# Two-layer tanh recurrence: start-up loads, PE warm-up, and a step loop widened to nearly every turn with its semaphore counts evened out

A Trainium2 kernel in raw Bass, reviewed for correctness before it was run.

## The reference

~~~python
import numpy as np
import jax
import jax.numpy as jnp
def _softmax(x, axis=-1):
    return jax.nn.softmax(x, axis=axis)
def _gelu(x):
    return jax.nn.gelu(x, approximate=True)
def _silu(x):
    return jax.nn.silu(x)
def _sigmoid(x):
    return jax.nn.sigmoid(x)
def _layernorm(x, axis=-1, eps=1e-05):
    m = jnp.mean(x, axis=axis, keepdims=True)
    v = jnp.var(x, axis=axis, keepdims=True)
    return (x - m) / jnp.sqrt(v + eps)
def _scatter_add(tgt, idx, src, axis=0):
    return tgt.at[idx].add(src)
def _segment_sum(src, seg, n):
    return jax.ops.segment_sum(src, seg, n)
kernel_name = 'mk_cond_resid_d2_seqx_r2_10ffca'
def setup_inputs(seed: int=0):
    np.random.seed(seed)
    _w = jnp.asarray
    def _rec_inputs():
        import jax
        import jax.numpy as jnp
        _rk = jax.random.key(seed)
        x = -7.109e-05 + 0.9999 * jax.random.normal(jax.random.fold_in(_rk, 1), (8, 1024, 512), jnp.float32)
        _lenS = 1024 - jax.random.randint(jax.random.fold_in(_rk, 7), (8,), 0, max(1, 1024 // 4) + 1, jnp.int32)
        _lenS2 = 1024 - jax.random.randint(jax.random.fold_in(_rk, 8), (8,), 0, max(1, 1024 // 4) + 1, jnp.int32)
        cond_1024 = -0.00356592 + 0.997978 * jax.random.normal(jax.random.fold_in(_rk, 11), (8, 512), jnp.float32)
        return (x, cond_1024)
    x, cond_1024 = _rec_inputs()
    def _L0_cond_setup():
        import jax, jax.numpy as jnp
        import numpy as np
        import math
        N, T, D, H = (128, 256, 512, 512)
        key = jax.random.key(seed)
        k1, k2, k3, k4 = jax.random.split(key, 4)
        x = jax.random.normal(k1, (N, T, D), dtype=jnp.float32)
        h0 = jax.random.normal(k2, (N, H), dtype=jnp.float32)
        Wx = jax.random.normal(k3, (D, H), dtype=jnp.float32) / math.sqrt(D)
        Wh = jax.random.normal(k4, (H, H), dtype=jnp.float32) / math.sqrt(H)
        b = jnp.zeros((H,), dtype=jnp.float32)
        return {'x': x, 'h0': h0, 'Wx': Wx, 'Wh': Wh, 'b': b}
    _L0_cond_all = _L0_cond_setup()
    _L0_cond_in = {k: v for k, v in _L0_cond_all.items() if k in ('Wx', 'Wh', 'b')}
    del _L0_cond_all
    def _L1_cond_setup():
        import jax, jax.numpy as jnp
        import numpy as np
        N, T, D, H = (128, 256, 512, 512)
        key = jax.random.key(seed)
        k1, k2, k3, k4 = jax.random.split(key, 4)
        x = jax.random.normal(k1, (N, T, D), dtype=jnp.float32)
        h0 = jax.random.normal(k2, (N, H), dtype=jnp.float32)
        Wx = jax.random.normal(k3, (D, H), dtype=jnp.float32) / np.sqrt(D)
        Wh = jax.random.normal(k4, (H, H), dtype=jnp.float32) / np.sqrt(H)
        b = jnp.zeros((H,), dtype=jnp.float32)
        return {'x': x, 'h0': h0, 'Wx': Wx, 'Wh': Wh, 'b': b}
    _L1_cond_all = _L1_cond_setup()
    _L1_cond_in = {k: v for k, v in _L1_cond_all.items() if k in ('Wx', 'Wh', 'b')}
    del _L1_cond_all
    return {'x': x, 'cond_1024': cond_1024, 'L0_cond_Wx': _L0_cond_in['Wx'], 'L0_cond_Wh': _L0_cond_in['Wh'], 'L0_cond_b': _L0_cond_in['b'], 'L1_cond_Wx': _L1_cond_in['Wx'], 'L1_cond_Wh': _L1_cond_in['Wh'], 'L1_cond_b': _L1_cond_in['b']}
def reference(x, cond_1024, L0_cond_Wx, L0_cond_Wh, L0_cond_b, L1_cond_Wx, L1_cond_Wh, L1_cond_b):
    import jax
    import jax.numpy as jnp
    def _L0_cond_ref(x, h0, Wx, Wh, b):
        import jax, jax.numpy as jnp
        import numpy as np
        import math
        N, T, D, H = (128, 256, 512, 512)
        xW = jnp.einsum('ntd,dh->nth', x, Wx) + b
        def step(h_prev, xw_t):
            h_next = jnp.tanh(h_prev @ Wh + xw_t)
            return (h_next, h_next)
        _, hs = jax.lax.scan(step, h0, jnp.swapaxes(xW, 0, 1))
        return jnp.swapaxes(hs, 0, 1)
    def _L1_cond_ref(x, h0, Wx, Wh, b):
        import jax, jax.numpy as jnp
        import numpy as np
        N, T, D, H = (128, 256, 512, 512)
        xW = jnp.einsum('ntd,dh->tnh', x, Wx) + b
        def step(h, xw_t):
            h_next = jnp.tanh(h @ Wh + xw_t)
            return (h_next, h_next)
        _, hs = jax.lax.scan(step, h0, xW)
        return jnp.swapaxes(hs, 0, 1)
    x = x + _L0_cond_ref(x, cond_1024, L0_cond_Wx, L0_cond_Wh, L0_cond_b)
    x = x + _L1_cond_ref(x, cond_1024, L1_cond_Wx, L1_cond_Wh, L1_cond_b)
    return x
_drawn_inputs = setup_inputs
def setup_inputs(seed=0):
    import zlib
    import numpy as np
    out = dict(_drawn_inputs(seed))
    spreads = {'L0_cond_b': (0.0, 0.1), 'L1_cond_b': (0.0, 0.1)}
    factors = {}
    for name, (base, spread) in spreads.items():
        noise = np.random.default_rng([zlib.crc32(name.encode()), seed]).standard_normal(out[name].shape)
        drawn = base * np.exp(spread * noise) if base else spread * noise
        out[name] = jnp.asarray(drawn.astype(out[name].dtype))
    for name, factor in factors.items():
        out[name] = (out[name] * factor).astype(out[name].dtype)
    return out
~~~

## The kernel before

This version passed the check below.

~~~python
from contextlib import ExitStack
import numpy as np
import concourse.bass as bass
from concourse import mybir
F32 = mybir.dt.float32
BF16 = mybir.dt.bfloat16
ALU = mybir.AluOpType
ACT = mybir.ActivationFunctionType
AX = mybir.AxisListType
P = 128
B, T, D = 8, 1024, 512
KC = D // P
KB = (2, 2)
PARTS = 3
QG = 4
S4 = 4
ROWS = S4 * B
COLS = KC * B
GRP = S4 * COLS
NG = T // S4
DMA = 16
RING = 8
HALF = 4 * (P + B)
LAG = RING
WARM = 6
PARTED = RING
FIRST = 2
AFTER = T // RING - 1
END = AFTER + 3
LAYERS = (0, 1)
def number(l, s):
    n = s - LAG * l
    return n if 0 <= n < T else None
ORDER = [(l, n) for s in range(T + LAG) for l in LAYERS if (n := number(l, s)) is not None]
STEP_AT = {step: i + 1 for i, step in enumerate(ORDER)}
PROJECT = (((0, 1), (0, 2)), ((0, 3), (1, 0)), ((1, 1), (1, 2)), ((1, 3), (0, 0)))
BLOCKS = ((0, 1, 2), (1, 0, 2), (2, 1, 3), (3, 1, 2))
LOWEST = (0, 0, 1, 1)
def build(nc, x, h_init, weights, out):
    ctx = ExitStack()
    with ctx:
        def sb(name, shape, dt=F32):
            return ctx.enter_context(nc.sbuf_tensor(name, shape, dt))
        def psum(name):
            return ctx.enter_context(nc.psum_tensor(name, [P, 512], F32))
        def sem(name):
            return ctx.enter_context(nc.semaphore(name))
        def upper(ap):
            return ap.bitcast(BF16).rearrange("p (n two) -> p n two", two=2)[:, :, 1]
        wx = [sb(f"wx{l}", [P, KC, D]) for l in LAYERS]
        wh = [sb(f"wh{l}", [P, KC, D]) for l in LAYERS]
        bias = [sb(f"bias{l}", [P, P]) for l in LAYERS]
        wh_rest = [sb(f"wh_rest{l}", [P, KB[l] * D]) for l in LAYERS]
        wh_part = [sb(f"wh_part{l}", [P, PARTS, KB[l] * D], BF16) for l in LAYERS]
        zeros = sb("zeros", [P, P], BF16)
        ones = sb("ones", [P, P])
        mask = sb("mask", [P, P])
        h_first = sb("h_first", [P, COLS])
        h = [sb(f"h{l}", [P, 2 * HALF + B]) for l in LAYERS]
        z = [[sb(f"z{l}_{i}", [P, COLS]) for i in range(2)] for l in LAYERS]
        zt = [[sb(f"zt{l}_{i}", [P, P]) for i in range(2)] for l in LAYERS]
        x_pe, x_dve, x_mid, x_out = ([sb(f"{name}{j}", [P, GRP]) for j in range(2)]
                                     for name in ("x_pe", "x_dve", "x_mid", "x_out"))
        ps_xw = [[psum(f"ps_xw{l}_{i}") for i in range(2)] for l in LAYERS]
        ps_rec = [[psum(f"ps_rec{l}_{i}") for i in range(2)] for l in LAYERS]
        s_wx0 = [sem(f"wx0_loaded{k}") for k in range(KC)]
        s_wx1 = sem("wx1_loaded")
        s_wh = [sem(f"wh_loaded{l}") for l in LAYERS]
        s_wrest = [sem(f"wh_rest{l}_made") for l in LAYERS]
        s_wpart = [sem(f"wh_part{l}_made") for l in LAYERS]
        s_bias = sem("bias_loaded")
        s_zeros = sem("zeros_made")
        s_ones = sem("ones_made")
        s_mask = sem("mask_made")
        s_marked = sem("banks_marked")
        s_clear = sem("cleared")
        s_first = sem("h_first_loaded")
        s_hinit = sem("h_first_placed")
        s_hrest = sem("h_first_rest")
        s_hsplit = sem("h_first_split")
        x_first = [sem(f"x_first{j}") for j in range(2)]
        s_seed = sem("first_banks_seeded")
        seed0_done = [sem(f"seed0_done{j}") for j in range(2)]
        proj_done = [sem(f"proj{l}_done") for l in LAYERS]
        begun = [sem(f"begun{l}") for l in LAYERS]
        rec_done = sem("rec_done")
        zt_done = [sem(f"zt{l}_done") for l in LAYERS]
        z_done = [sem(f"z{l}_done") for l in LAYERS]
        rest_done = [sem(f"rest{l}_done") for l in LAYERS]
        split_done = [[sem(f"split{l}_done{j}") for j in range(2)] for l in LAYERS]
        mid_done = sem("mid_done")
        out_done = sem("out_done")
        h_last = sem("h_last")
        x_pe_loaded = [sem(f"x_pe_loaded{j}") for j in range(2)]
        x_dve_loaded = [sem(f"x_dve_loaded{j}") for j in range(2)]
        out_free = [sem(f"out_free{j}") for j in range(2)]
        h_done = [sem(f"h_done{j}") for j in range(2)]
        def h_count(l, n):
            s = n + LAG * l
            steps = [(m, t) for t in range(s - s % S4, s + 1) for m in LAYERS
                     if number(m, t) is not None and (m, number(m, t)) != (0, T - 1)]
            return h_done[s // S4 % 2], steps.index((l, s)) + 1
        def is_split(l, n):
            return (n >= 0 if l else n >= PARTED - 1) and n < T - 1
        def split_count(l, n):
            s = n + LAG * l
            steps = [t for t in range(s - s % S4, s + 1) if is_split(l, t - LAG * l)]
            return split_done[l][s // S4 % 2], len(steps)
        block = ctx.enter_context(nc.Block())
        def window(n):
            w = n % RING
            return w // 4 * HALF + w % 4 * P + (32 if w % 4 == 3 else 0), B * ((n + 1) % 4)
        def h_step(l, n):
            at, _ = window(n)
            return h[l][:, at:at + P].rearrange("p (k r) -> p k r", r=ROWS)
        def h_of(l, n):
            off = window(n)[1]
            return h_step(l, n)[:, :, off:off + B]
        def h_bits(l, n):
            at, _ = window(n)
            return h[l][:, at:at + P].bitcast(BF16).rearrange("p (k r two) -> p k r two", r=ROWS, two=2)[:, :, :, 1]
        def h_cols(n, part):
            at = BLOCKS[(n + 1) % S4][part] * B
            return slice(at, at + B)
        def x_of(xs, n):
            return xs[n // S4 % 2][:, :].rearrange("p (k s b) -> p s k b", s=S4, b=B)[:, n % S4]
        @block.sync
        def _(sp):
            def load(xs, loaded, c):
                sp.dma_start(xs[c % 2][:, :], x[:, c, :]).then_inc(loaded[c % 2], DMA)
            sp.dma_start(x_pe[0][:, :], x[:, 0, :]).then_inc(x_first[0], DMA)
            for k in range(KC):
                sp.dma_start(wx[0][:, k, :], weights[0][0][:, k, :]).then_inc(s_wx0[k], DMA)
            sp.dma_start(x_pe[1][:, :], x[:, 1, :]).then_inc(x_first[1], DMA)
            load(x_dve, x_dve_loaded, 0)
            load(x_dve, x_dve_loaded, 1)
            sp.wait_ge(s_wh[0], DMA)
            sp.dma_start(wh[1][:, :, :], weights[1][1]).then_inc(s_wh[1], DMA)
            sp.dma_start(wx[1][:, :, :], weights[1][0]).then_inc(s_wx1, DMA)
            for c in range(1, NG + 4):
                if 2 <= c + 1 < NG:
                    sp.wait_ge(proj_done[0], c)
                    load(x_pe, x_pe_loaded, c + 1)
                if c >= 4:
                    sp.wait_ge(out_done, S4 * (c - 3))
                    sp.dma_start(out[:, c - 4, :], x_out[c % 2][:, :]).then_inc(out_free[c % 2], DMA)
                if 2 <= c < NG:
                    sp.wait_ge(mid_done, c - 1)
                    load(x_dve, x_dve_loaded, c)
            for e in out_free:
                sp.wait_ge(e, NG // 2 * DMA)
        @block.tensor
        def _(pe):
            def rows(bank, g):
                return bank[32 * g:32 * g + 32, 0:P]
            def project(l, c, k):
                src = (x_mid if l else x_pe)[c % 2][:, k * ROWS:(k + 1) * ROWS]
                for g in range(QG):
                    mm = pe.matmul(rows(ps_xw[l][c % 2], g), src, wx[l][:, k, g * P:(g + 1) * P], start=False,
                                   stop=False, skip_group_check=True, tile_position=(0, 32 * g))
                if k == KC - 1:
                    mm.then_inc(proj_done[l], 1)
            def recur(l, n):
                bank = ps_rec[l][n % 2]
                whole = range(KC) if l == 0 and n < PARTED else range(KB[l], KC)
                if n:
                    pe.wait_ge(*h_count(l, n - 1))
                else:
                    pe.wait_ge(s_wh[l], DMA)
                    pe.wait_ge(begun[l], 1)
                for k in whole:
                    for g in range(QG):
                        mm = pe.matmul(rows(bank, g), h_step(l, n - 1)[:, k, :], wh[l][:, k, g * P:(g + 1) * P],
                                       start=False, stop=k == KC - 1 and whole.start == 0, skip_group_check=True,
                                       tile_position=(0, 32 * g))
                if (l, n) in ((0, PARTED), (1, 0)):
                    pe.wait_ge(s_wpart[l], PARTS)
                if is_split(l, n - 1):
                    pe.wait_ge(*split_count(l, n - 1))
                elif l and not n:
                    pe.wait_ge(s_hsplit, 1)
                for k in range(whole.start):
                    for i in range(PARTS):
                        for g in range(QG):
                            at = k * D + g * P
                            mm = pe.matmul(rows(bank, g), h_bits(l, n - 1)[:, k, :], wh_part[l][:, i, at:at + P],
                                           start=False, stop=k == whole.start - 1 and i == PARTS - 1,
                                           skip_group_check=True, tile_position=(0, 32 * g))
                mm.then_inc(rec_done, 1)
            def projection(s, half):
                l, k = PROJECT[s % S4][half]
                c = (s - 5) // S4 if l else (s + 1) // S4 + 1
                if 0 <= c < NG:
                    if k == 0 and l == 0:
                        pe.wait_ge(seed0_done[c % 2], 1)
                    if k == 0 and (l, c) == (1, 0):
                        pe.wait_ge(s_wx1, DMA)
                        pe.wait_ge(mid_done, 1)
                    project(l, c, k)
            def turn(r):
                for s in range(RING * r, RING * (r + 1)):
                    for l in LAYERS:
                        if (n := number(l, s)) is not None:
                            recur(l, n)
                        projection(s, l)
            pe.wait_ge(s_zeros, 1)
            for i in range(WARM):
                for bank in (*ps_xw[0], *ps_xw[1], *ps_rec[0], *ps_rec[1]):
                    for g in range(QG):
                        mm = pe.matmul(rows(bank, g), zeros[:, 0:ROWS], zeros[:, :], start=True, stop=False,
                                       skip_group_check=True, tile_position=(0, 32 * g))
            mm.then_inc(s_marked, 1)
            pe.wait_ge(x_first[0], DMA)
            pe.wait_ge(s_seed, 1)
            for k in range(KC):
                pe.wait_ge(s_wx0[k], DMA)
                project(0, 0, k)
            pe.wait_ge(x_first[1], DMA)
            pe.wait_ge(s_seed, 4)
            project(0, 1, 0)
            pe.wait_ge(s_hinit, 2)
            for r in range(FIRST):
                turn(r)
            with pe.Fori(0, AFTER - FIRST, 1):
                turn(FIRST)
            for r in range(AFTER, END):
                turn(r)
        @block.scalar
        def _(act):
            def seed(l, c):
                return act.activation(ps_xw[l][c % 2][:, 0:P], bias[l][:, :], ACT.Copy)
            def begin(l, n):
                c, t = n // S4, n % S4
                if t == 0:
                    act.wait_ge(proj_done[l], c + 1)
                act.activation(ps_rec[l][n % 2][:, 0:P], ps_xw[l][c % 2][:, 0:P], ACT.Copy,
                               scale=mask[:, 32 * t:32 * t + 1]).then_inc(begun[l], 1)
            def tanh(l, n):
                act.wait_ge(z_done[l], n + 1)
                act.activation(h_of(l, n), z[l][n % 2][:, :].rearrange("p (k b) -> p k b", k=KC), ACT.Tanh).then_inc(
                    h_last if (l, n) == (0, T - 1) else h_count(l, n)[0], 1)
            def slot(s):
                last = None
                for l in LAYERS:
                    if (m := number(l, s - 1)) is not None and (l, m) != (0, T - 1):
                        last = (l, m)
                for l in LAYERS:
                    if (n := number(l, s)) is not None:
                        tanh(l, n)
                    if l == 1 and s % S4 == 0 and s:
                        done, count = h_count(*last)
                        act.sem_inc(done, -count)
                    if l == 0 and s % S4 == 1 and 2 <= (c := (s + 7) // S4) < NG:
                        act.wait_ge(x_pe_loaded[c % 2], DMA * (c // 2))
                    if l == 0 and s % S4 == 0 and 2 <= (c := s // S4) <= NG:
                        act.wait_ge(mid_done, c)
                    if (n := number(l, s + 2)) is not None and n >= 2:
                        begin(l, n)
                    elif l == 1 and s + 2 == LAG + 1:
                        begin(l, 0)
                        begin(l, 1)
                    if l == 0 and s % S4 == 1 and 2 <= (c := (s + 7) // S4) < NG:
                        act.wait_ge(begun[0], S4 * (c - 1))
                        seed(0, c).then_inc(seed0_done[c % 2], 1)
                    if l == 0 and s % S4 == 1 and 2 <= (c := (s + 3) // S4) < NG:
                        act.sem_inc(seed0_done[c % 2], -1)
                    if l == 1 and s % S4 == 3 and 2 <= (c := s // S4) < NG:
                        act.wait_ge(begun[1], S4 * (c - 1))
                        seed(1, c)
            for l in LAYERS:
                act.dma_start(bias[l][:, :], weights[l][2]).then_inc(s_bias, DMA)
            act.dma_start(wh[0][:, :, :], weights[0][1]).then_inc(s_wh[0], DMA)
            act.wait_ge(s_marked, 1)
            act.wait_ge(s_bias, 2 * DMA)
            for l, c in ((0, 0), (0, 1), (1, 0), (1, 1)):
                seed(l, c).then_inc(s_seed, 1)
            act.wait_ge(s_mask, 1)
            begin(0, 0)
            begin(0, 1)
            for s in range(T + LAG):
                slot(s)
        @block.gpsimd
        def _(pool):
            pool.dma_start(h_first[:, :], h_init).then_inc(s_first, DMA)
            for l in LAYERS:
                pool.memset(h[l][:, :], 0.0).then_inc(s_clear, 1)
            for l in LAYERS:
                pool.wait_ge(s_wh[l], DMA)
                full, rest = wh[l][:, 0:KB[l], :].rearrange("p k d -> p (k d)"), wh_rest[l][:, :]
                pool.tensor_tensor(rest, full, upper(full), ALU.subtract).then_inc(s_wrest[l], 1)
                pool.tensor_copy(wh_part[l][:, 0, :], upper(full)).then_inc(s_wpart[l], 1)
                pool.wait_ge(s_wrest[l], 1)
                pool.tensor_copy(wh_part[l][:, 1, :], upper(rest)).then_inc(s_wpart[l], 1)
                pool.tensor_tensor(wh_part[l][:, 2, :], rest, upper(rest), ALU.subtract).then_inc(s_wpart[l], 1)
        @block.vector
        def _(dve):
            def turn(l, n):
                dve.wait_ge(rec_done, STEP_AT[l, n])
                dve.transpose(zt[l][n % 2][:, :], ps_rec[l][n % 2][:, 0:P]).then_inc(zt_done[l], 1)
            def total(l, n):
                at = LOWEST[n % S4] * B
                dve.wait_ge(zt_done[l], n + 1)
                dve.tensor_reduce(z[l][n % 2][:, :].rearrange("p (k b) -> p k b", k=KC),
                                  zt[l][n % 2][:, :].rearrange("p (k r) -> p k r", r=ROWS)[
                                      :, :, at:at + PARTS * B].rearrange("p k (i b) -> p k b i", b=B),
                                  AX.X, ALU.add).then_inc(z_done[l], 1)
            def rest(l, n, part):
                step, to, of, tiles = h_step(l, n), h_cols(n, part), h_cols(n, part - 1), slice(0, KB[l])
                return dve.tensor_tensor(step[:, tiles, to], step[:, tiles, of], h_bits(l, n)[:, tiles, of],
                                         ALU.subtract)
            def rest_first(l, n):
                if is_split(l, n):
                    dve.wait_ge(*h_count(l, n))
                    rest(l, n, 1).then_inc(rest_done[l], 1)
            def rest_second(l, n):
                if is_split(l, n):
                    dve.wait_ge(rest_done[l], n + 1 if l else n + 2 - PARTED)
                    rest(l, n, 2).then_inc(split_count(l, n)[0], 1)
            def lower(l, n):
                if (n + LAG * l) % S4 == 0 and is_split(l, n - 1):
                    done, count = split_count(l, n - 1)
                    dve.sem_inc(done, -count)
            def sum_mid(n):
                c, t = n // S4, n % S4
                if n >= 2 * S4:
                    dve.wait_ge(out_done, n - 2 * S4 + 1)
                if n == T - 1:
                    dve.wait_ge(h_last, 1)
                add = dve.tensor_tensor(x_of(x_mid, n), x_of(x_dve, n), h_of(0, n), ALU.add)
                if t == S4 - 1:
                    add.then_inc(mid_done, 1)
            def sum_out(n):
                c, t = n // S4, n % S4
                if t == 0 and c >= 2:
                    dve.wait_ge(out_free[c % 2], DMA * (c // 2))
                if n == T - 1:
                    dve.wait_ge(*h_count(1, n))
                dve.tensor_tensor(x_of(x_out, n), x_of(x_mid, n), h_of(1, n), ALU.add).then_inc(out_done, 1)
            def sums(s):
                c = (s + S4 - 1) // S4
                if s % S4 == 0 and c < NG:
                    dve.wait_ge(x_dve_loaded[c % 2], DMA * (c // 2 + 1))
                if (n := number(1, s - 1)) is not None:
                    sum_out(n)
                if (n := number(0, s - 1)) is not None:
                    sum_mid(n)
            def slot(s):
                n0, n1, before = number(0, s), number(1, s), number(1, s - 1)
                if n0 is not None:
                    turn(0, n0)
                if before is not None:
                    rest_second(1, before)
                if n0 is not None:
                    lower(0, n0)
                    total(0, n0)
                sums(s)
                if n0 is not None:
                    rest_first(0, n0)
                if n1 is not None:
                    turn(1, n1)
                if n0 is not None:
                    rest_second(0, n0)
                if n1 is not None:
                    lower(1, n1)
                    total(1, n1)
                    rest_first(1, n1)
            dve.memset(zeros[:, :], 0.0).then_inc(s_zeros, 1)
            dve.memset(ones[:, :], 0.0).then_inc(s_ones, 1)
            dve.wait_ge(s_ones, 1)
            for t in range(S4):
                at = (ROWS + B) * t
                dve.memset(ones[:, at:at + B], 1.0).then_inc(s_ones, 1)
            dve.wait_ge(s_ones, 1 + S4)
            dve.transpose(mask[:, :], ones[:, :]).then_inc(s_mask, 1)
            dve.wait_ge(s_clear, 2)
            dve.wait_ge(s_first, DMA)
            for dst in (h_of(0, -1), h_of(1, -1)):
                dve.tensor_copy(dst, h_first[:, :].rearrange("p (k b) -> p k b", k=KC)).then_inc(s_hinit, 1)
            dve.wait_ge(s_hinit, 2)
            rest(1, -1, 1).then_inc(s_hrest, 1)
            dve.wait_ge(s_hrest, 1)
            rest(1, -1, 2).then_inc(s_hsplit, 1)
            for s in range(T + LAG + 1):
                slot(s)
def kernel(x, cond_1024, L0_cond_Wx, L0_cond_Wh, L0_cond_b, L1_cond_Wx, L1_cond_Wh, L1_cond_b):
    import concourse.bacc as bacc
    from concourse.bass_utils import run_bass_kernel_spmd
    packed = np.ascontiguousarray
    x, cond = np.asarray(x), np.asarray(cond_1024)
    arrays = {
        "x_t": packed(x.reshape(B, T // S4, S4, QG, KC, 32).transpose(3, 5, 1, 4, 2, 0).reshape(P, T // S4, GRP)),
        "cond_t": packed(cond.reshape(B, QG, KC, 32).transpose(1, 3, 2, 0).reshape(P, COLS)),
    }
    for l, (wx, wh, b) in enumerate(((L0_cond_Wx, L0_cond_Wh, L0_cond_b), (L1_cond_Wx, L1_cond_Wh, L1_cond_b))):
        for name, w in (("wx", wx), ("wh", wh)):
            arrays[f"{name}{l}_in"] = packed(
                np.asarray(w).reshape(QG, KC, 32, D).transpose(0, 2, 1, 3).reshape(P, KC, D))
        arrays[f"b{l}_in"] = packed(np.repeat(np.asarray(b).reshape(QG, P), 32, axis=0))
    nc = bacc.Bacc("TRN2", target_bir_lowering=False, num_devices=1)
    ap = {n: nc.dram_tensor(n, a.shape, mybir.dt.from_np(a.dtype), kind="ExternalInput").ap()
          for n, a in arrays.items()}
    out = nc.dram_tensor("out_t", (P, T // S4, GRP), F32, kind="ExternalOutput").ap()
    build(nc, ap["x_t"], ap["cond_t"], [(ap[f"wx{l}_in"], ap[f"wh{l}_in"], ap[f"b{l}_in"]) for l in (0, 1)], out)
    r = run_bass_kernel_spmd(nc, [arrays], core_ids=[0])
    got = np.asarray(r.results[0]["out_t"])
    return np.ascontiguousarray(
        got.reshape(QG, 32, T // S4, KC, S4, B).transpose(5, 2, 4, 0, 3, 1).reshape(B, T, D))
~~~

## The change

The change shortens the start and end of a two-layer tanh recurrence and rolls almost all PE turns into one loop. Layer 0's weights arrive in per-tile DMAs from two queues, the tanh table is loaded early, and wide zero matmuls keep the PE clock up while it waits. To let one body serve turns 1 to 127, layer 1's missing steps just before its start are counted as if they had happened: ScalarE adds placeholder increments to `h_done`, and VectorE credits `split_done` with `S4` at once. Layer 0's projection also runs one dummy group and the first tile of a second past the end, so that the last looped turn matches the others.

~~~diff
--- before.py
+++ after.py
@@ -17,17 +17,18 @@
 ROWS = S4 * B
 COLS = KC * B
 GRP = S4 * COLS
 NG = T // S4
+BANK = 512
 DMA = 16
 RING = 8
 HALF = 4 * (P + B)
 LAG = RING
-WARM = 6
-PARTED = RING
-FIRST = 2
-AFTER = T // RING - 1
-END = AFTER + 3
+WARM = (12, 6, 4)
+IDLE = 3
+PARTED = S4
+FIRST = 1
+AFTER = T // RING
 LAYERS = (0, 1)
 def number(l, s):
     n = s - LAG * l
     return n if 0 <= n < T else None
@@ -41,9 +42,9 @@
     with ctx:
         def sb(name, shape, dt=F32):
             return ctx.enter_context(nc.sbuf_tensor(name, shape, dt))
         def psum(name):
-            return ctx.enter_context(nc.psum_tensor(name, [P, 512], F32))
+            return ctx.enter_context(nc.psum_tensor(name, [P, BANK], F32))
         def sem(name):
             return ctx.enter_context(nc.semaphore(name))
         def upper(ap):
             return ap.bitcast(BF16).rearrange("p (n two) -> p n two", two=2)[:, :, 1]
@@ -51,9 +52,10 @@
         wh = [sb(f"wh{l}", [P, KC, D]) for l in LAYERS]
         bias = [sb(f"bias{l}", [P, P]) for l in LAYERS]
         wh_rest = [sb(f"wh_rest{l}", [P, KB[l] * D]) for l in LAYERS]
         wh_part = [sb(f"wh_part{l}", [P, PARTS, KB[l] * D], BF16) for l in LAYERS]
-        zeros = sb("zeros", [P, P], BF16)
+        zeros = sb("zeros", [P, BANK], BF16)
+        table = sb("table", [P, 1])
         ones = sb("ones", [P, P])
         mask = sb("mask", [P, P])
         h_first = sb("h_first", [P, COLS])
         h = [sb(f"h{l}", [P, 2 * HALF + B]) for l in LAYERS]
@@ -64,21 +66,21 @@
         ps_xw = [[psum(f"ps_xw{l}_{i}") for i in range(2)] for l in LAYERS]
         ps_rec = [[psum(f"ps_rec{l}_{i}") for i in range(2)] for l in LAYERS]
         s_wx0 = [sem(f"wx0_loaded{k}") for k in range(KC)]
         s_wx1 = sem("wx1_loaded")
-        s_wh = [sem(f"wh_loaded{l}") for l in LAYERS]
+        s_wh0 = [sem(f"wh0_loaded{k}") for k in range(KC)]
+        s_wh1 = sem("wh1_loaded")
         s_wrest = [sem(f"wh_rest{l}_made") for l in LAYERS]
         s_wpart = [sem(f"wh_part{l}_made") for l in LAYERS]
-        s_bias = sem("bias_loaded")
+        s_bias = [sem(f"bias{l}_loaded") for l in LAYERS]
         s_zeros = sem("zeros_made")
         s_ones = sem("ones_made")
         s_mask = sem("mask_made")
         s_marked = sem("banks_marked")
         s_clear = sem("cleared")
         s_first = sem("h_first_loaded")
         s_hinit = sem("h_first_placed")
         s_hrest = sem("h_first_rest")
-        s_hsplit = sem("h_first_split")
         x_first = [sem(f"x_first{j}") for j in range(2)]
         s_seed = sem("first_banks_seeded")
         seed0_done = [sem(f"seed0_done{j}") for j in range(2)]
         proj_done = [sem(f"proj{l}_done") for l in LAYERS]
@@ -94,15 +96,16 @@
         x_pe_loaded = [sem(f"x_pe_loaded{j}") for j in range(2)]
         x_dve_loaded = [sem(f"x_dve_loaded{j}") for j in range(2)]
         out_free = [sem(f"out_free{j}") for j in range(2)]
         h_done = [sem(f"h_done{j}") for j in range(2)]
+        def counted(l, s):
+            return LAG - S4 <= s < T + LAG if l else 0 <= s < T - 1
         def h_count(l, n):
             s = n + LAG * l
-            steps = [(m, t) for t in range(s - s % S4, s + 1) for m in LAYERS
-                     if number(m, t) is not None and (m, number(m, t)) != (0, T - 1)]
+            steps = [(m, t) for t in range(s - s % S4, s + 1) for m in LAYERS if counted(m, t)]
             return h_done[s // S4 % 2], steps.index((l, s)) + 1
         def is_split(l, n):
-            return (n >= 0 if l else n >= PARTED - 1) and n < T - 1
+            return (n >= -S4 if l else n >= PARTED - 1) and n < T - 1
         def split_count(l, n):
             s = n + LAG * l
             steps = [t for t in range(s - s % S4, s + 1) if is_split(l, t - LAG * l)]
             return split_done[l][s // S4 % 2], len(steps)
@@ -128,16 +131,19 @@
         def _(sp):
             def load(xs, loaded, c):
                 sp.dma_start(xs[c % 2][:, :], x[:, c, :]).then_inc(loaded[c % 2], DMA)
             sp.dma_start(x_pe[0][:, :], x[:, 0, :]).then_inc(x_first[0], DMA)
-            for k in range(KC):
+            for k in (0, 2):
                 sp.dma_start(wx[0][:, k, :], weights[0][0][:, k, :]).then_inc(s_wx0[k], DMA)
+            for k in (0, 2):
+                sp.dma_start(wh[0][:, k, :], weights[0][1][:, k, :]).then_inc(s_wh0[k], DMA)
             sp.dma_start(x_pe[1][:, :], x[:, 1, :]).then_inc(x_first[1], DMA)
             load(x_dve, x_dve_loaded, 0)
+            for e in s_wh0:
+                sp.wait_ge(e, DMA)
+            sp.dma_start(wh[1][:, :, :], weights[1][1]).then_inc(s_wh1, DMA)
+            sp.dma_start(wx[1][:, :, :], weights[1][0]).then_inc(s_wx1, DMA)
             load(x_dve, x_dve_loaded, 1)
-            sp.wait_ge(s_wh[0], DMA)
-            sp.dma_start(wh[1][:, :, :], weights[1][1]).then_inc(s_wh[1], DMA)
-            sp.dma_start(wx[1][:, :, :], weights[1][0]).then_inc(s_wx1, DMA)
             for c in range(1, NG + 4):
                 if 2 <= c + 1 < NG:
                     sp.wait_ge(proj_done[0], c)
                     load(x_pe, x_pe_loaded, c + 1)
@@ -162,24 +168,24 @@
                     mm.then_inc(proj_done[l], 1)
             def recur(l, n):
                 bank = ps_rec[l][n % 2]
                 whole = range(KC) if l == 0 and n < PARTED else range(KB[l], KC)
-                if n:
+                if l or n:
                     pe.wait_ge(*h_count(l, n - 1))
                 else:
-                    pe.wait_ge(s_wh[l], DMA)
-                    pe.wait_ge(begun[l], 1)
+                    pe.wait_ge(s_hinit, 2)
+                    pe.wait_ge(begun[0], 1)
                 for k in whole:
+                    if (l, n) == (0, 0):
+                        pe.wait_ge(s_wh0[k], DMA)
                     for g in range(QG):
                         mm = pe.matmul(rows(bank, g), h_step(l, n - 1)[:, k, :], wh[l][:, k, g * P:(g + 1) * P],
                                        start=False, stop=k == KC - 1 and whole.start == 0, skip_group_check=True,
                                        tile_position=(0, 32 * g))
-                if (l, n) in ((0, PARTED), (1, 0)):
-                    pe.wait_ge(s_wpart[l], PARTS)
+                if (l, n) == (0, PARTED):
+                    pe.wait_ge(s_wpart[0], PARTS)
                 if is_split(l, n - 1):
                     pe.wait_ge(*split_count(l, n - 1))
-                elif l and not n:
-                    pe.wait_ge(s_hsplit, 1)
                 for k in range(whole.start):
                     for i in range(PARTS):
                         for g in range(QG):
                             at = k * D + g * P
@@ -189,9 +195,9 @@
                 mm.then_inc(rec_done, 1)
             def projection(s, half):
                 l, k = PROJECT[s % S4][half]
                 c = (s - 5) // S4 if l else (s + 1) // S4 + 1
-                if 0 <= c < NG:
+                if 0 <= c < NG or l == 0 and s < T:
                     if k == 0 and l == 0:
                         pe.wait_ge(seed0_done[c % 2], 1)
                     if k == 0 and (l, c) == (1, 0):
                         pe.wait_ge(s_wx1, DMA)
@@ -201,31 +207,40 @@
                 for s in range(RING * r, RING * (r + 1)):
                     for l in LAYERS:
                         if (n := number(l, s)) is not None:
                             recur(l, n)
+                        if (l, s) == (0, 0):
+                            pe.wait_ge(x_first[1], DMA)
+                            project(0, 1, 0)
+                        if l and s >= T + LAG - S4 and s < T + LAG - 1:
+                            warm(ps_rec[0][0], IDLE)
                         projection(s, l)
+            def warm(bank, rounds):
+                for i in range(rounds):
+                    for g in range(QG):
+                        pe.matmul(bank[32 * g:32 * g + 32, :], zeros[:, 0:ROWS], zeros[:, :], start=True, stop=False,
+                                  skip_group_check=True, tile_position=(0, 32 * g))
             pe.wait_ge(s_zeros, 1)
-            for i in range(WARM):
-                for bank in (*ps_xw[0], *ps_xw[1], *ps_rec[0], *ps_rec[1]):
-                    for g in range(QG):
-                        mm = pe.matmul(rows(bank, g), zeros[:, 0:ROWS], zeros[:, :], start=True, stop=False,
-                                       skip_group_check=True, tile_position=(0, 32 * g))
+            for bank in (*ps_xw[0], *ps_xw[1], *ps_rec[0], *ps_rec[1]):
+                for g in range(QG):
+                    mm = pe.matmul(rows(bank, g), zeros[:, 0:ROWS], zeros[:, 0:P], start=True, stop=False,
+                                   skip_group_check=True, tile_position=(0, 32 * g))
             mm.then_inc(s_marked, 1)
+            warm(ps_rec[1][1], WARM[0])
             pe.wait_ge(x_first[0], DMA)
             pe.wait_ge(s_seed, 1)
             for k in range(KC):
                 pe.wait_ge(s_wx0[k], DMA)
                 project(0, 0, k)
-            pe.wait_ge(x_first[1], DMA)
-            pe.wait_ge(s_seed, 4)
-            project(0, 1, 0)
-            pe.wait_ge(s_hinit, 2)
+                if k % 2:
+                    warm(ps_rec[1][1], WARM[k // 2 + 1])
             for r in range(FIRST):
                 turn(r)
+            pe.wait_ge(s_wh1, DMA)
+            pe.wait_ge(s_wpart[1], PARTS)
             with pe.Fori(0, AFTER - FIRST, 1):
                 turn(FIRST)
-            for r in range(AFTER, END):
-                turn(r)
+            turn(AFTER)
         @block.scalar
         def _(act):
             def seed(l, c):
                 return act.activation(ps_xw[l][c % 2][:, 0:P], bias[l][:, :], ACT.Copy)
@@ -239,17 +254,14 @@
                 act.wait_ge(z_done[l], n + 1)
                 act.activation(h_of(l, n), z[l][n % 2][:, :].rearrange("p (k b) -> p k b", k=KC), ACT.Tanh).then_inc(
                     h_last if (l, n) == (0, T - 1) else h_count(l, n)[0], 1)
             def slot(s):
-                last = None
-                for l in LAYERS:
-                    if (m := number(l, s - 1)) is not None and (l, m) != (0, T - 1):
-                        last = (l, m)
+                last = [(l, s - 1 - LAG * l) for l in LAYERS if counted(l, s - 1)]
                 for l in LAYERS:
                     if (n := number(l, s)) is not None:
                         tanh(l, n)
                     if l == 1 and s % S4 == 0 and s:
-                        done, count = h_count(*last)
+                        done, count = h_count(*last[-1])
                         act.sem_inc(done, -count)
                     if l == 0 and s % S4 == 1 and 2 <= (c := (s + 7) // S4) < NG:
                         act.wait_ge(x_pe_loaded[c % 2], DMA * (c // 2))
                     if l == 0 and s % S4 == 0 and 2 <= (c := s // S4) <= NG:
@@ -258,35 +270,45 @@
                         begin(l, n)
                     elif l == 1 and s + 2 == LAG + 1:
                         begin(l, 0)
                         begin(l, 1)
-                    if l == 0 and s % S4 == 1 and 2 <= (c := (s + 7) // S4) < NG:
+                        act.wait_ge(begun[1], 2)
+                    if l == 1 and n is None and counted(l, s) and s < LAG:
+                        act.sem_inc(h_done[s // S4 % 2], 1)
+                    if l == 0 and s % S4 == 1 and 2 <= (c := (s + 7) // S4) < NG + 2:
                         act.wait_ge(begun[0], S4 * (c - 1))
                         seed(0, c).then_inc(seed0_done[c % 2], 1)
-                    if l == 0 and s % S4 == 1 and 2 <= (c := (s + 3) // S4) < NG:
+                    if l == 0 and s % S4 == 1 and 2 <= (c := (s + 3) // S4) < NG + 2:
                         act.sem_inc(seed0_done[c % 2], -1)
                     if l == 1 and s % S4 == 3 and 2 <= (c := s // S4) < NG:
                         act.wait_ge(begun[1], S4 * (c - 1))
                         seed(1, c)
+            act.dma_start(bias[0][:, :], weights[0][2]).then_inc(s_bias[0], DMA)
+            for k in (1, 3):
+                act.dma_start(wx[0][:, k, :], weights[0][0][:, k, :]).then_inc(s_wx0[k], DMA)
+            for k in (1, 3):
+                act.dma_start(wh[0][:, k, :], weights[0][1][:, k, :]).then_inc(s_wh0[k], DMA)
+            act.dma_start(bias[1][:, :], weights[1][2]).then_inc(s_bias[1], DMA)
+            act.wait_ge(s_zeros, 1)
+            act.activation(table[:, :], zeros[:, 0:1], ACT.Tanh)
+            act.wait_ge(s_marked, 1)
             for l in LAYERS:
-                act.dma_start(bias[l][:, :], weights[l][2]).then_inc(s_bias, DMA)
-            act.dma_start(wh[0][:, :, :], weights[0][1]).then_inc(s_wh[0], DMA)
-            act.wait_ge(s_marked, 1)
-            act.wait_ge(s_bias, 2 * DMA)
-            for l, c in ((0, 0), (0, 1), (1, 0), (1, 1)):
-                seed(l, c).then_inc(s_seed, 1)
-            act.wait_ge(s_mask, 1)
-            begin(0, 0)
-            begin(0, 1)
+                act.wait_ge(s_bias[l], DMA)
+                for c in range(2):
+                    seed(l, c).then_inc(s_seed, 1)
+                if l == 0:
+                    act.wait_ge(s_mask, 1)
+                    begin(0, 0)
+                    begin(0, 1)
             for s in range(T + LAG):
                 slot(s)
         @block.gpsimd
         def _(pool):
+            pool.memset(h[1][:, :], 0.0).then_inc(s_clear, 1)
             pool.dma_start(h_first[:, :], h_init).then_inc(s_first, DMA)
             for l in LAYERS:
-                pool.memset(h[l][:, :], 0.0).then_inc(s_clear, 1)
-            for l in LAYERS:
-                pool.wait_ge(s_wh[l], DMA)
+                for e in (s_wh1,) if l else s_wh0[0:KB[0]]:
+                    pool.wait_ge(e, DMA)
                 full, rest = wh[l][:, 0:KB[l], :].rearrange("p k d -> p (k d)"), wh_rest[l][:, :]
                 pool.tensor_tensor(rest, full, upper(full), ALU.subtract).then_inc(s_wrest[l], 1)
                 pool.tensor_copy(wh_part[l][:, 0, :], upper(full)).then_inc(s_wpart[l], 1)
                 pool.wait_ge(s_wrest[l], 1)
@@ -364,8 +386,9 @@
                     lower(1, n1)
                     total(1, n1)
                     rest_first(1, n1)
             dve.memset(zeros[:, :], 0.0).then_inc(s_zeros, 1)
+            dve.memset(h[0][:, :], 0.0).then_inc(s_clear, 1)
             dve.memset(ones[:, :], 0.0).then_inc(s_ones, 1)
             dve.wait_ge(s_ones, 1)
             for t in range(S4):
                 at = (ROWS + B) * t
@@ -378,9 +401,9 @@
                 dve.tensor_copy(dst, h_first[:, :].rearrange("p (k b) -> p k b", k=KC)).then_inc(s_hinit, 1)
             dve.wait_ge(s_hinit, 2)
             rest(1, -1, 1).then_inc(s_hrest, 1)
             dve.wait_ge(s_hrest, 1)
-            rest(1, -1, 2).then_inc(s_hsplit, 1)
+            rest(1, -1, 2).then_inc(split_count(1, -1)[0], S4)
             for s in range(T + LAG + 1):
                 slot(s)
 def kernel(x, cond_1024, L0_cond_Wx, L0_cond_Wh, L0_cond_b, L1_cond_Wx, L1_cond_Wh, L1_cond_b):
     import concourse.bacc as bacc
~~~

## The check

The check is the build for the chip, then a run in the instruction-level simulator with its race detector on. The run must end, and the outputs must be finite and agree with the reference within bounds. The ways it can end:

A. it passes
B. a data race: two accesses to the same memory (SBUF, PSUM or DRAM) that nothing orders, a PSUM bank conflict among them
C. a semaphore race: a wait that different increments can meet, or an increment or clear that is not ordered with a wait and can change what the wait sees
D. deadlock or hang: instructions wait on each other for ever, whether the build finds the cycle, the simulator stops, or the run times out
E. NaN or inf turns up in an output or on the way
F. wrong values: finite, but they differ from the reference by more than the check allows
G. a read of memory that was never written or still holds another tile's data, or an access out of bounds
H. the build refuses the kernel: no space, an operand or instruction that the hardware rules do not allow, or a check of the builder such as low-precision accumulation
I. the chip stops the program with an error

## The review, before the run

**Riskiest: `h_done` in slots 4 to 7.** The new `counted(l, s)` counts layer 1 from `LAG - S4` = 4. For s = 7, `h_count` therefore lists (0,4), (1,4), (0,5), (1,5), (0,6), (1,6), (0,7), (1,7). `h_count(0, 7)` is 7 and `h_count(1, -1)` is 8, both on `h_done[1]`.

Layer 1 has no tanh in these slots, so four placeholders must come from `if l == 1 and n is None and counted(l, s) and s < LAG: act.sem_inc(...)`. By then `n` is no longer `number(l, s)`. A few lines earlier, `if (n := number(l, s + 2)) is not None and n >= 2:` has rebound it. For l = 1:
- s = 4: `number(1, 6)` is None, so +1.
- s = 5: `number(1, 7)` is None, so +1.
- s = 6: `number(1, 8)` is 0, so nothing is emitted.
- s = 7: `number(1, 9)` is 1. The `elif` emits both begins and `act.wait_ge(begun[1], 2)`, but no placeholder follows.

`h_done[1]` receives four tanh increments and two placeholders, 6 in all. `recur(0, 7)` needs 5 and passes. `rest_first(0, 7)` on VectorE needs 7, and so does `recur(0, 8)`, the first wait in the PE loop. ScalarE reaches slot 8 and waits for `z_done[0]` at 9, which needs `recur(0, 8)`. The next increments of `h_done[1]` belong to slot 12. PE, VectorE and ScalarE wait on one another for ever.

**Second doubt: the placeholder at s = 4.** It follows `tanh(0, 4)` and `begin(0, 6)` with no wait on either. The Trainium skill (PSUM — Partial Sum Buffer) says a sequencer-only instruction waits for dispatch of earlier work, not its completion. If `sem_inc` behaves so, `h_done[1] >= 1` in `recur(0, 5)` could be met by the placeholder before the tanh has written `h`. At s = 5, `act.wait_ge(begun[0], 8)` happens to cover it. A strict detector could report s = 4 before the hang; if it treats same-engine increments as ordered, the hang comes first.

**Checked and found sound**
- Turn coverage: turn 0, 127 loop trips and turn 128 give 129 × 8 = 1032 = `T + LAG` slots.
- End counts: layer 0's last step is excluded, so `h_count(1, 1015)` is 7. PE uses it only in `turn(AFTER)`, where it is computed at build time.
- `split_done`: `rest(1, -1, 2)` adds 4, `recur(1, 0)` waits for 4, and `lower(1, 0)` subtracts 4. Layer 0 starts at n = 3 with count 1, and `lower(0, 4)` subtracts 1. A compute increment of 4 is unusual and carries a small build risk.
- `rest_done[0]`: `n + 2 - PARTED` is 1 at n = 3.
- Dummy projections: PE waits for `seed0_done` at c = 256 and 257. ScalarE seeds both in slots 1017 and 1021 and lowers them in 1021 and 1025, after the PE waits. No DMA then targets `x_pe`.
- Seeds: `recur(0, 0)` waits for `begun[0]`, which follows both layer 0 seeds, so `project(0, 1, 0)` is covered.
- `warm` on `ps_rec[1][1]` ends long before `begin(1, 1)`. The tail `warm` on `ps_rec[0][0]` starts after its last transpose at n = 1022. A 512-column fp32 output is exactly one bank.
- Weights: PE waits for each `s_wh0[k]`. GpSimd waits for the two tiles it splits. `s_wh1` and `s_wpart[1]` are waited for before the loop.
- Clears: `s_clear` collects one increment from GpSimd and one from VectorE, and the wait is for both.
- Numerics: the split-weight arithmetic is unchanged. `PARTED` moves from 8 to 4 and is matched by `is_split`.

Least trustworthy: the placeholder condition in ScalarE's `slot`, which tests a rebound `n`.

Chances: A 2%, B 5%, C 27%, D 60%, E 1%, F 1%, G 1%, H 2%, I 1%.

Forecast: D.

## The result

The version failed with a semaphore race.

~~~text
SemaphoreRace: DVE (I-11739) waits for semaphore $154 h_done1 >= 1, which can be met by Activation (I-2989) (incremented it to 1) and also by Activation (I-2992) (incremented it to 2): on hardware the wait may pass after either.
~~~

## The repair

A later version passed the same check. Against the failing version:

~~~diff
--- before.py
+++ after.py
@@ -272,7 +272,8 @@
                         begin(l, 0)
                         begin(l, 1)
                         act.wait_ge(begun[1], 2)
-                    if l == 1 and n is None and counted(l, s) and s < LAG:
+                    if l == 1 and s < LAG and counted(l, s):
+                        act.wait_ge(*h_count(0, s))
                         act.sem_inc(h_done[s // S4 % 2], 1)
                     if l == 0 and s % S4 == 1 and 2 <= (c := (s + 7) // S4) < NG + 2:
                         act.wait_ge(begun[0], S4 * (c - 1))
~~~

## Why

The race is in slot 4 of ScalarE, between `tanh(0, 4)` and the first placeholder increment.

`h_count(0, 4)` lists only (0,4) up to layer 0, so it is `h_done[1]` at 1. With `counted(1, 4)` true, the next count, 2, belongs to the placeholder `act.sem_inc(h_done[s // S4 % 2], 1)`. At s = 4 ScalarE emits, in order:

1. the tanh activation, which increments `h_done[1]` when it completes;
2. the activation of `begin(0, 6)`, which has no wait because t = 2;
3. `act.sem_inc(done, -count)`, which takes 4 off `h_done[0]`;
4. the placeholder on `h_done[1]`.

No `wait_ge` stands between the first and the fourth. The `mid_done` wait needs `s // S4 >= 2`, and the `begun[0]` wait needs `s % S4 == 1`. These four instructions fit the numbers in the message: I-2989 takes the semaphore to 1 and I-2992, three later, takes it to 2. No other placeholder can make a 2, since the one at s = 5 makes a 4.

The waiter is VectorE's `rest_first(0, 4)`, `dve.wait_ge(*h_count(l, n))`, which is `h_done[1]` >= 1. It means "the tanh has written `h`". The tanh increments on completion, while the placeholder waits for nothing. If the placeholder lands first, the semaphore reads 1 with `h` not yet written. PE's `recur(0, 5)` waits for the same value and is exposed in the same way; the message names only VectorE.

In later slots of that parity, such as slot 12, the second increment is a layer 1 tanh. It needs `z_done[1]`, which VectorE produces after its own wait in `rest_first(0, n)`. So VectorE's wait had no such pair there in the old scheme.

**The repair.** `act.wait_ge(*h_count(0, s))` makes ScalarE wait for its own tanh to complete before the placeholder. The counts are then 1→2, 3→4, 5→6 and 7→8 at s = 4 to 7, and the wait for 1 cannot pass before the tanh has completed. This cures the race, because the placeholder now follows the write that the wait stands for.

The other edited line, which drops `n is None`, has nothing to do with the message. It removes a second fault. `n` was rebound by `(n := number(l, s + 2))`, so it is 0 at s = 6 and 1 at s = 7, and both placeholders were skipped. `h_done[1]` would have stopped at 6. `recur(0, 8)` and `rest_first(0, 7)` need 7, and ScalarE's `tanh(0, 8)` needs `recur(0, 8)` to finish. That hang follows from the code, but no run shows it, since the tool reported the race of slot 4.

The evidence does not show whether the new wait alone would have exposed the hang (not run). It also does not show whether the placeholder at s = 5, which follows a wait on `begun[0]` at 8, would have been reported.

## On a chip

It could do harm: the Trainium skill (PSUM — Partial Sum Buffer) says that a sequencer-only instruction's increment may fire while earlier engine work is still in flight, and its VectorE page counts semaphore operations among those the sequencer handles alone. By the code, VectorE and PE could then read the `h` of step 4 before the tanh writes it, when it still holds the zeros of the memset. The missing placeholders would also stop the chip by plain counting; neither effect was run.

## The review in hindsight

The review found the faulty place and the right mechanism as its "second doubt", but forecast D and gave C 27%. The condition "if it treats same-engine increments as ordered, the hang comes first" was sound as stated. The wrong step was to leave it open and put the weight on the hang.

The code points to the answer. The kernel waits for its own engine's results in many places: `dve.wait_ge(zt_done[l], n + 1)` follows VectorE's own transpose, and `act.wait_ge(begun[0], S4 * (c - 1))` follows ScalarE's own `begin`. The change itself adds `act.wait_ge(begun[1], 2)` on ScalarE's own increments. Such waits would be idle if program order on one engine were enough.

The order in time then decides the letter. The unordered pair arises in slot 4 and the hang only in slots 7 and 8, and the check runs with its race detector on. The arithmetic for the hang (two of four placeholders, 6 against 7) agrees with the line the repair removed, though no run shows it.

The review named PE's `recur(0, 5)` as the waiter and did not mention that VectorE's `rest_first(0, 4)` waits for the same value.

## What to carry to other kernels

When a bare `sem_inc` is put on a semaphore that engine instructions also raise on completion, check what orders it after the completion of every raise that a waiter for a lower count stands for; here a wait of the issuing engine for the count before it did so. Without such an order a waiter can take the bare increment for the real one. Program order on one engine does not by itself order a bare `sem_inc` after an earlier engine instruction's completion. When two faults are found in one kernel, place both in time: a race in an early slot can be reported before a hang that needs later slots.
